# A change to a kernel

A Trainium2 kernel in raw Bass. Each change is traced through the code before it is run; then its result is given, and at the end why.

## The inputs

From the reference program:

~~~python
kernel_name = 'mk_gnn_preln_d1_gnn_r8_5a7bb6'
~~~

The reference program's inputs, by name, type and shape:

~~~text
x: float32 [12500, 16]
src: int32 [400000]
dst: int32 [400000]
edge_attr_8: float32 [400000, 8]
L0_gnn_edge_w: float32 [3, 8, 256]
L0_gnn_edge_b: float32 [3, 256]
L0_gnn_root_w: float32 [3, 16, 16]
L0_gnn_root_b: float32 [3, 16]
L0_gnn_bn_gamma: float32 [2, 16]
L0_gnn_bn_beta: float32 [2, 16]
L0_gnn_pred_w: float32 [16, 16]
L0_gnn_pred_b: float32 [16]
~~~

## The kernel

This version passes the check below. Parts that the changes do not touch are left out, as marked.

~~~python
from contextlib import ExitStack
import concourse.bass as bass
from concourse import mybir
P = 128
ALU = mybir.AluOpType
ACT = mybir.ActivationFunctionType
AX_X = mybir.AxisListType.X
F32 = mybir.dt.float32
F32R = mybir.dt.float32r
I16 = mybir.dt.int16
I32 = mybir.dt.int32
U8 = mybir.dt.uint8
TILES = 25
PICKED = 10
FETCHED = TILES - PICKED
FOLD = 4
FOLD_BITS = 2
BANKS = 4
SLOTS = 5
PAIR = 2
CUT = 13
ROUNDS = 4
QUAD = 4
PARTS = (slice(0, 5), slice(5, 10))
HALF = 5
KEYS = 3
TURNS = 3
BATCH = 3
BATCHES = 3
RESTS = {1: 2, 6: 0, 11: 1}
LEAD = (20, 10, 10)
TRIPLE = 3
WIN = 112
NODE_P = 125
ROOM = 4
SUB = 4
EPS = 1e-5
CREDIT = SLOTS
def gnn_kernel(nc, x, src, dst, edge_attr, edge_w, edge_b, root_w, root_b, gamma, beta, pred_w, pred_b, out):
    N, D = x.shape
    E, F = edge_attr.shape
    L = edge_w.shape[0]
    FD = F * D
    GE = P * TILES
    G = E // GE
    BODIES = G // SLOTS
    PER = N // NODE_P
    CHUNKS = PER // SUB
    CN = NODE_P * SUB
    WINDOWS = -(-N // WIN)
    assert E == G * GE and G == BODIES * SLOTS and FD == P and D * (F + 1) <= 512
    assert N == NODE_P * PER and PER == CHUNKS * SUB and CHUNKS % SLOTS == 0 and CN <= 512
    FINE = -(-N // (P * FOLD))
    SELW = FINE * D
    assert SELW <= 512
    table = nc.dram_tensor("node_table", [N, D], F32, kind="Internal").ap()
    keys = nc.dram_tensor("edge_keys", [G * PICKED, P], I16, kind="Internal").ap()
    def parts(a, tail=""):
        v = a.rearrange(f"(g e) {tail} -> g e {tail}", g=G)
        return [w.rearrange(f"g (p j) {tail} -> g p j {tail}", p=P)
                for w in (v[:, 0:P * FETCHED], v[:, P * FETCHED:GE])]
    src_f, src_p = parts(src)
    dst_f, dst_p = parts(dst)
    ea_f, ea_p = parts(edge_attr, "f")
    cols_f, cols_p = slice(0, FETCHED), slice(FETCHED, TILES)
    with ExitStack() as ctx:
        def sb(name, shape, dt=F32):
            return ctx.enter_context(nc.sbuf_tensor(name, shape, dt))
        def ps(name, shape):
            return ctx.enter_context(nc.psum_tensor(name, shape, F32))
        def sem(name):
            return ctx.enter_context(nc.semaphore(name))
        idx = [sb(f"idx{u}", [P, FETCHED], I32) for u in range(SLOTS)]
        ea = [sb(f"ea{u}", [P, TILES, F]) for u in range(SLOTS)]
        WIDTH = D + FD
        CUTS, WHOLES = CUT * WIDTH, (TILES - CUT) * WIDTH
        ROUND = CUTS // ROUNDS
        WHOLE, SPLIT = slice(0, TILES - CUT), slice(TILES - CUT, TILES)
        EARLY = BATCHES * BATCH
        LATE = slice(EARLY, TILES - CUT)
        assert EARLY <= WHOLE.stop <= FETCHED
        assert CUTS % ROUNDS == 0 and ROUND <= 512
        xbig = sb("xbig", [P, CUTS + PAIR * WHOLES])
        xs = xbig[:, 0:CUTS].rearrange("p (a b) -> p a b", b=WIDTH)
        row_room = sb("row_room", [P, max(WHOLES, PER * D)])
        rows = row_room[0:NODE_P, 0:PER * D].rearrange("p (m d) -> p m d", d=D)
        xw = [xbig[:, CUTS + i * WHOLES:CUTS + (i + 1) * WHOLES].rearrange("p (a b) -> p a b", b=WIDTH)
              for i in range(PAIR)]
        xw.append(row_room[:, 0:WHOLES].rearrange("p (a b) -> p a b", b=WIDTH))
        x_far = xbig[:, 0:CUTS + WHOLES].rearrange("p (a b) -> p a b", b=WIDTH)
        hot = [sb(f"hot{i}", [P, TILES, WIN], F32R) for i in range(PAIR)]
        cut_room = sb("cut_room", [P, max(CUTS, ROOM * SUB * NODE_P)])
        xcut = cut_room[:, 0:CUTS]
        xparts = sb("xparts", [P, 2, CUT, WIDTH], F32R)
# ... lines 95 to 105 left out
        NODES = FOLD * SELW
# ... lines 107 to 111 left out
        GP = G * PICKED
        USED = max(PER * D, NODES)
# ... lines 114 to 145 left out
        eps = sb("eps", [P, 1])
        z = sb("z", [WIN, D + FD])
        z_lower = sb("z_lower", [WIN, D + FD])
        zT = sb("zT", [P, QUAD, WIN])
        zxT = sb("zxT", [D, QUAD, WIN])
# ... lines 151 to 165 left out
        bn_t = sb("bn_t", [D, 1])
        bn_b = sb("bn_b", [D, 1])
        bn_diag = sb("bn_diag", [D, 2 * D])
        far_idx, far_ea, far_rel = (
            distance[i][:].rearrange("p a b -> p (a b)").bitcast(dt)[:, 0:n]
            for i, dt, n in ((0, I32, TILES), (1, F32, TILES * F), (2, F32, TILES)))
        far_ea = far_ea.rearrange("p (j f) -> p j f", f=F)
        far_col = sb("far_col", [P, 1])
        far_col_i = sb("far_col_i", [P, 1], I32)
        bank = [ps(f"bank{i}", [P, 512]) for i in range(8)]
        QUADS = -(-G // QUAD)
        assert QUAD * WIN <= 512
        p_z = bank[0][0:WIN, 0:D + FD]
        p_agg = bank[2][0:D, 0:QUAD * WIN].rearrange("d (q w) -> d q w", w=WIN)
        p_parts = bank[0][0:WIN, 0:2 * (D + FD)]
        Z_T = 2 * (D + FD)
        assert Z_T + 2 * WIN <= 512
        p_zT, p_zxT = bank[0][:, Z_T:Z_T + WIN], bank[0][0:D, Z_T + WIN:Z_T + 2 * WIN]
        p_cut = bank[1][:, 0:ROUND]
        p_sel = [bank[3 + i][:, 0:SELW] for i in range(BANKS)]
        p_t = [bank[i][0:NODE_P, 0:SUB * D].rearrange("p (m d) -> p m d", d=D) for i in range(TURNS)]
        WIDE = TILES * F
        assert PAIR * WIDE + WIN <= 512
        p_ea = [bank[7][:, i * WIDE:(i + 1) * WIDE].rearrange("p (j f) -> p j f", f=F) for i in range(PAIR)]
        p_col = bank[7][:, PAIR * WIDE:PAIR * WIDE + WIN]
        p_norm = bank[6][0:NODE_P, 0:2 * D]
        p_r = [bank[i][0:D, 0:CN].rearrange("d (m p) -> d m p", m=SUB) for i in range(TURNS, 2 * TURNS)]
        s_const = sem("const_loaded")
        s_dst = sem("dst_loaded")
        s_iota = sem("iota_done")
        s_v = sem("vector_step")
# ... lines 197 to 227 left out
        s_nodes = sem("nodes_split")
        s_dist = sem("distances_ready")
        s_low = sem("low_onehot_ready")
        s_pick = sem("tile_picked")
        s_taken = sem("pick_taken")
        s_mask = sem("masks_ready")
        s_xg = sem("picks_summed")
        s_xc = sem("rows_copied")
        s_ea = sem("features_in_psum")
        s_col = sem("columns_in_psum")
        s_hot = sem("onehot_ready")
        s_prod = sem("products_ready")
        s_early = sem("early_products_ready")
        s_batch = [[sem(f"batch{i}_gathered{u}") for u in range(SLOTS)] for i in range(BATCHES)]
        s_seg = sem("segments_summed")
        s_cut = sem("products_cut")
        s_upper = sem("upper_parts_set")
        s_round = sem("upper_round_in_psum")
        s_first_prod = sem("split_products_ready")
        s_lower = sem("lower_parts_set")
        s_zl = sem("lower_sums_copied")
        s_z = sem("sums_joined")
        s_T = sem("sums_transposed")
        s_zT = sem("transposed_copied")
        s_mm = sem("messages_ready")
        s_add = sem("messages_added")
        s_x = sem("x_loaded")
        s_out = sem("output_written")
        s_mark = sem("wait_passed")
        s_fgo = sem("far_group_begun")
        s_fload = sem("far_edges_loaded")
# ... lines 259 to 269 left out
        def chunk_of(c):
            return agg[:, 0:N].rearrange("d (p m) -> d m p", m=PER)[:, bass.ds(c * SUB, SUB), :]
        def run_of(c):
            return agg[:, c * CN:(c + 1) * CN].rearrange("d (m p) -> d m p", m=SUB)
        def bodies(eng):
            for b in range(BODIES):
                yield b, b == 0, b == BODIES - 1
        def node_chunks(eng, n0):
            for c in range(CHUNKS):
                yield c, c % SLOTS, n0 + c
        def quad_of(layer, g):
            return layer * QUADS + g // QUAD
        LATER = FETCHED - EARLY
        def batch_of(j, u):
            return s_batch[j // BATCH][u] if j < EARLY else s_gath[u]
        def land_first(eng, body, u, count):
            for i in range(BATCHES):
                some = min(BATCH, max(0, count - i * BATCH))
                if body * BATCH + some:
                    eng.wait_ge(s_batch[i][u], (body * BATCH + some) * 16)
            if body * LATER + max(0, count - EARLY):
                eng.wait_ge(s_gath[u], (body * LATER + max(0, count - EARLY)) * 16)
        def early_to(layer, g):
            return BATCHES * (sum(G - n for n in LEAD[:layer]) + max(0, g - LEAD[layer] + 1))
        def ends_quad(g):
            return g % QUAD == QUAD - 1 or g == G - 1
        def apart(eng):
            eng.sem_inc(s_mark, 1)
        FAR = WINDOWS - 1
        def farthest(eng):
            eng.wait_ge(s_flag, 1)
            return eng.value_load(far_i[0:1, 0:1], min_val=0, max_val=N)
        @block.sync
        def _(sp):
# ... lines 304 to 312 left out
            def write_table(layer):
                sp.wait_ge(s_rows, layer + 1)
                sp.dma_start(table.rearrange("(p m) d -> p m d", m=PER), rows).then_inc(s_table, 16)
                sp.wait_ge(s_table, layer * 16 + 16)
                sp.wait_ge(s_tail, layer + 1)
                whole = N // P
                by_block = table[0:whole * P, :].rearrange("(m p) d -> p m d", p=P)
                for k in range(FOLD):
                    count = len(range(k, whole, FOLD))
                    sp.dma_start(nodes_raw[:, k, 0:count, :], by_block[:, k::FOLD, :]).then_inc(s_nload, 16)
                sp.dma_start(nodes_raw[0:N - whole * P, whole % FOLD, whole // FOLD, :],
                             table[whole * P:N, :]).then_inc(s_nload, 16)
            def load_far(layer):
                with sp.Fori(0, G) as g:
                    n = layer * G + g
                    sp.wait_ge(s_fgo, n + 1)
                    for cols, of_src, of_ea in ((cols_f, src_f, ea_f), (cols_p, src_p, ea_p)):
                        sp.dma_start(far_idx[:, cols], of_src[bass.ds(g, 1), :, :]
                                     .rearrange("g p j -> (g p) j")).then_inc(s_fload, 16)
                        sp.dma_start(far_ea[:, cols, :], of_ea[bass.ds(g, 1), :, :, :]
                                     .rearrange("g p j f -> (g p) j f")).then_inc(s_fload, 16)
            def load_edges(layer, b, u):
                sp.wait_ge(s_prod, layer * G + b * SLOTS + (u + 1))
                early = early_to(layer, (b - 1) * SLOTS + u) if b else early_to(layer - 1, G - SLOTS + u) if layer else 0
                if early:
                    sp.wait_ge(s_early, early)
                g = bass.ds(b * SLOTS + u, 1)
                sp.dma_start(idx[u][:], src_f[g, :, :].rearrange("g p j -> (g p) j")).then_inc(s_idx[u], 16)
                sp.dma_start(ea[u][:, cols_f, :], ea_f[g, :, :, :]
                             .rearrange("g p j f -> (g p) j f")).then_inc(s_idx[u], 16)
                sp.dma_start(ea[u][:, cols_p, :], ea_p[g, :, :, :]
                             .rearrange("g p j f -> (g p) j f")).then_inc(s_idx[u], 16)
            def load_keys(layer, b, u):
                sp.wait_ge(s_keyd, 16)
                sp.wait_ge(s_low, (layer * G + b * SLOTS) * 2 + (2 * u + 2 * CREDIT - 2))
                sp.dma_start(
                    key[u % KEYS][:].rearrange("p t e -> p (t e)"),
                    keys[bass.ds((b * SLOTS + u) * PICKED, PICKED), :].rearrange("(a t) e -> a (t e)", a=1)
                    .to_broadcast([P, PICKED * P])).then_inc(s_key[u], 16)
            AHEAD = 2
            def load_others(layer):
                for u in range(AHEAD, SLOTS):
                    load_keys(layer, 0, u)
                for b in range(1, BODIES):
                    for u in range(SLOTS):
                        load_edges(layer, b, u)
                        load_keys(layer, b, u)
                far = farthest(sp)
                with sp.If(far > WIN - 1):
                    load_far(layer)
                sp.sem_inc(s_mark, 1)
# ... lines 364 to 383 left out
        def _(pool):
            pool.iota(col_i[:], [[1, P]], base=0, channel_multiplier=0).then_inc(s_iota, 1)
            pool.iota(row_i[:], [[0, 1]], base=0, channel_multiplier=1).then_inc(s_iota, 1)
            for k in range(FOLD):
                pool.iota(low_id_i[:, k:k + 1], [[0, 1]], base=k * P, channel_multiplier=1).then_inc(s_iota, 1)
            def gather_far(layer):
                with pool.Fori(0, G) as g:
                    pool.wait_ge(s_fload, (layer * G + g) * 64 + 64)
                    apart(pool)
                    for j in range(TILES):
                        pool.indirect_dma_start(
                            out=x_far[:, j, 0:D], out_offset=None, in_=table[:, :],
                            in_offset=bass.IndirectOffsetOnAxis(ap=far_idx[:, j:j + 1], axis=0),
                        ).then_inc(s_fgath, 16)
            def multiply(layer, g, i):
                if g >= LEAD[layer]:
                    k = layer * G + g
                    u = g % SLOTS
                    here = slice(i * BATCH, (i + 1) * BATCH)
                    pool.wait_ge(s_batch[i][u], (layer * BODIES + g // SLOTS + 1) * 16 * BATCH)
                    pool.wait_ge(s_seg, k + CREDIT - 2)
                    nc.gpsimd.tensor_tensor(
                        xw[k % TRIPLE][:, here, D:D + FD].rearrange("p j (f d) -> p j f d", d=D),
                        xg[u][:, here, :].unsqueeze(2).to_broadcast([P, BATCH, F, D]),
                        ea[u][:, here, :].unsqueeze(3).to_broadcast([P, BATCH, F, D]), ALU.mult).then_inc(s_early, 1)
            def gather(layer):
                pool.wait_ge(s_table, layer * 16 + 16)
                apart(pool)
                for b in range(BODIES):
                    for u in range(SLOTS):
                        pool.wait_ge(s_idx[u], (layer * BODIES + b) * 48 + 48)
                        pool.wait_ge(s_seg, layer * G + b * SLOTS + (u + 1))
                        apart(pool)
                        for j in range(FETCHED):
                            if j in RESTS:
                                multiply(layer, b * SLOTS + u - (RESTS[j] == BATCHES - 1), RESTS[j])
                                if b * SLOTS + u < LEAD[layer]:
                                    land_first(pool, layer * BODIES + b, u, j)
                            pool.indirect_dma_start(
                                out=xg[u][:, j, :], out_offset=None, in_=table[:, :],
                                in_offset=bass.IndirectOffsetOnAxis(ap=idx[u][:, j:j + 1], axis=0),
                            ).then_inc(batch_of(j, u), 16)
                multiply(layer, G - 1, BATCHES - 1)
                far = farthest(pool)
                with pool.If(far > WIN - 1):
                    gather_far(layer)
                pool.sem_inc(s_mark, 1)
            for layer in range(L):
                gather(layer)
        @block.vector
        def _(dve):
            steps = [0]
            def step(ins):
                steps[0] += 1
                ins.then_inc(s_v, 1)
                dve.wait_ge(s_v, steps[0])
            dve.sem_inc(s_dist, 1)
            for _ in range(2 * CREDIT):
                dve.sem_inc(s_low, 1)
            for _ in range(PICKED):
                dve.sem_inc(s_taken, 1)
            def clear_tail():
                nc.vector.memset(nodes_raw[:, :, N // (P * FOLD):FINE, :], 0.0).then_inc(s_tail, 1)
            for _ in range(CREDIT):
                dve.sem_inc(s_prod, 1)
                dve.sem_inc(s_add, 1)
                dve.sem_inc(s_node, 1)
# ... lines 451 to 500 left out
            def set_weights(layer):
                nc.vector.tensor_copy(w_now[:], w_all[:, bass.ds(layer, 1), :].rearrange("p l o -> p (l o)"))
                nc.vector.tensor_copy(eb_now[:], eb_all[:, bass.ds(layer, 1), :].rearrange("p l o -> p (l o)"))
                nc.vector.tensor_copy(rw_now[:], rw_all[:, bass.ds(layer, 1), :].rearrange("p l o -> p (l o)")
                                      ).then_inc(s_w, 1)
            def root_sums(layer):
                for c, u, n in node_chunks(dve, layer * 2 * CHUNKS):
                    dve.wait_ge(s_root, n + (1 + CREDIT))
                    nc.vector.tensor_scalar(run_of(c), p_r[u % TURNS], rb_all[:, bass.ds(layer, 1)], None,
                                            ALU.add).then_inc(s_node, 1)
                dve.wait_ge(s_node, (layer * 2 + 1) * CHUNKS + CREDIT)
                apart(dve)
            def segments_far(layer):
                with dve.Fori(0, G) as g:
# ... lines 515 to 519 left out
                    dve.wait_ge(s_fload, n * 64 + 64)
                    dve.wait_ge(s_fgath, n * (16 * TILES) + 16 * TILES)
                    products(x_far, x_far[:, :, 0:D], far_ea).then_inc(s_fprod, 1)
                    with dve.Fori(0, FAR) as w:
                        m = n * FAR + w
                        dve.wait_ge(s_fv, done + w * 3 + 1)
                        nc.vector.tensor_scalar(far_rel, far_rel, -float(WIN), None, ALU.add).then_inc(s_fv, 1)
                        nc.vector.tensor_scalar(far_col[:], far_col[:], float(WIN), float(N), ALU.add,
                                                ALU.min).then_inc(s_fv, 1)
                        dve.wait_ge(s_fv, done + w * 3 + 3)
                        onehots(hot[0], far_rel).then_inc(s_fhot, 1)
                        nc.vector.tensor_copy(far_col_i[:], far_col[:]).then_inc(s_fv, 1)
                        dve.wait_ge(s_fv, done + w * 3 + 4)
                        apart(dve)
                        base = dve.value_load(far_col_i[0:1, 0:1], min_val=0, max_val=N)
# ... lines 535 to 538 left out
                        apart(dve)
            def onehots(buf, rel):
                return nc.vector.tensor_tensor(
                    buf[:], p_col.unsqueeze(1).to_broadcast([P, TILES, WIN]),
                    rel.unsqueeze(2).to_broadcast([P, TILES, WIN]), ALU.is_equal)
            def products(buf, rows_of, features):
                tiles = buf.shape[1]
                xj = rows_of.unsqueeze(2).to_broadcast([P, tiles, F, D])
                ef = features.unsqueeze(3).to_broadcast([P, tiles, F, D])
                return nc.vector.tensor_tensor(
                    buf[:, :, D:D + FD].rearrange("p j (f d) -> p j f d", d=D), xj, ef, ALU.mult)
            def split_nodes(layer):
                dve.wait_ge(s_keyd, 16)
                dve.wait_ge(s_nload, (layer + 1) * (16 * (FOLD + 1)))
                nc.vector.tensor_scalar(nodes_cut.bitcast(I32), nodes_raw.bitcast(I32), -(1 << 12), None,
                                        ALU.bitwise_and).then_inc(s_split, 1)
                dve.wait_ge(s_split, layer + 1)
                upper, lower = (nodes[i][:].rearrange("p k d f -> p k f d") for i in (1, 0))
                nc.vector.tensor_copy(upper, nodes_cut)
                nc.vector.tensor_tensor(lower, nodes_raw, nodes_cut, ALU.subtract).then_inc(s_nodes, 1)
                dve.wait_ge(s_nodes, layer + 1)
            def compare_targets(layer, b, u):
                k = layer * G + b * SLOTS + u
                dve.wait_ge(s_seg, k + CREDIT - 1)
                rel = dst_rel[:, bass.ds(b * SLOTS + u, 1), :].rearrange("p g j -> p (g j)")
                onehots(hot[k % PAIR], rel).then_inc(s_hot, 1)
            def set_masks(layer, b, u):
                k = layer * G + b * SLOTS + u
                g = b * SLOTS + u
                dve.wait_ge(s_taken, k * PICKED)
                nc.vector.tensor_tensor(
                    mask[k % PAIR][:], p_col[:, 0:FINE].unsqueeze(1).to_broadcast([P, PICKED, FINE]),
                    fine[:, g * PICKED:(g + 1) * PICKED].unsqueeze(2).to_broadcast([P, PICKED, FINE]),
                    ALU.is_equal).then_inc(s_mask, 1)
            def take_picks(layer, b, u, half, lower_of=None):
# ... lines 574 to 577 left out
                for t in range(t0, t1):
                    dve.wait_ge(s_pick, k * PICKED + t + (1 + PICKED))
                    nc.vector.tensor_tensor(
                        spread[:, t - t0, :, :],
                        mask[k % PAIR][:, t, :].unsqueeze(1).to_broadcast([P, D, FINE]),
                        p_sel[t % BANKS].rearrange("p (d f) -> p d f", d=D), ALU.mult).then_inc(s_taken, 1)
                    if lower_of is not None and t < ROUNDS:
                        take_lower(lower_of, t)
                dve.wait_ge(s_taken, k * PICKED + (t1 + PICKED))
                nc.vector.tensor_reduce(xg[u % SLOTS][:, FETCHED + t0:FETCHED + t1, :],
                                        spread[:, 0:t1 - t0, :, :], AX_X, ALU.add).then_inc(s_xg, 1)
            def multiply_split(layer, b, u):
                k = layer * G + b * SLOTS + u
                body = layer * BODIES + b
                dve.wait_ge(s_ea, k + 1)
                dve.wait_ge(s_gath[u], (body + 1) * 16 * LATER)
                dve.wait_ge(s_xg, k * 2 + 2)
                if k:
                    dve.wait_ge(s_lower, ROUNDS * k)
                products(xs, xg[u][:, SPLIT, :], p_ea[k % PAIR][:, SPLIT, :]).then_inc(s_first_prod, 1)
            def multiply_whole(layer, b, u):
                k = layer * G + b * SLOTS + u
                body = layer * BODIES + b
                dve.wait_ge(s_gath[u], (body + 1) * 16 * LATER)
                dve.wait_ge(s_seg, k + CREDIT - 2)
                if b * SLOTS + u < LEAD[layer]:
                    for i in range(BATCHES):
                        dve.wait_ge(s_batch[i][u], (body + 1) * 16 * BATCH)
                    products(xw[k % TRIPLE], xg[u][:, WHOLE, :], p_ea[k % PAIR][:, WHOLE, :]).then_inc(s_prod, 1)
                else:
                    products(xw[k % TRIPLE][:, LATE, :], xg[u][:, LATE, :],
                             p_ea[k % PAIR][:, LATE, :]).then_inc(s_prod, 1)
            def cut_upper(k):
                dve.wait_ge(s_xc, 2 * k + 1)
                dve.wait_ge(s_first_prod, k + 1)
                if k:
                    dve.wait_ge(s_upper, k)
                nc.vector.tensor_scalar(xcut.bitcast(I32), xbig[:, 0:CUTS].bitcast(I32), -(1 << 12), None,
                                        ALU.bitwise_and).then_inc(s_cut, 1)
            def take_lower(k, r):
                here = slice(r * ROUND, (r + 1) * ROUND)
                lower = xparts[:, 1, :, :].rearrange("p a b -> p (a b)")
                dve.wait_ge(s_round, ROUNDS * k + r + 1)
                dve.wait_ge(s_seg, k + CREDIT)
                nc.vector.tensor_tensor(lower[:, here], xbig[:, here], p_cut, ALU.subtract).then_inc(s_lower, 1)
            def join(k):
                dve.wait_ge(s_zl, k + 1)
                nc.vector.tensor_tensor(z[:], z_lower[:], p_z, ALU.add).then_inc(s_z, 1)
            def add_quad(layer, g):
                group = range(g - g % QUAD, g + 1)
                bases = [dve.value_load(base_i[0:1, i:i + 1], min_val=0, max_val=N - 1) for i in group]
                dve.wait_ge(s_mm, quad_of(layer, g) + 1)
                for i, base in zip(group, bases):
                    here = agg[:, bass.ds(base, WIN)]
                    dve.wait_ge(s_add, layer * G + i + CREDIT)
                    nc.vector.tensor_tensor(here, here, p_agg[:, i % QUAD, :], ALU.add).then_inc(s_add, 1)
            def copy_features(layer, b, u):
                body = layer * BODIES + b + u // SLOTS
                k = layer * G + b * SLOTS + u
                u = u % SLOTS
                dve.wait_ge(s_idx[u], body * 48 + 48)
                dve.wait_ge(s_prod, k + CREDIT - 1)
                nc.vector.tensor_copy(p_ea[k % PAIR], ea[u][:]).then_inc(s_ea, 1)
            def segments(layer):
                copy_features(layer, 0, 0)
# ... lines 643 to 645 left out
                take_picks(layer, 0, 0, 1)
                for b, first, last in bodies(dve):
                    for u in range(SLOTS):
                        another = not (last and u == SLOTS - 1)
                        k = layer * G + b * SLOTS + u
                        multiply_split(layer, b, u)
# ... lines 652 to 668 left out
                add_quad(layer, G - 1)
                dve.wait_ge(s_add, layer * G + (G + CREDIT))
                apart(dve)
                far = farthest(dve)
# ... lines 673 to 681 left out
            BN_STEPS = 6
            for layer in range(L - 1):
                segments(layer)
                taken = [0]
                def link(ins):
                    taken[0] += 1
                    ins.then_inc(s_v, 1)
                    dve.wait_ge(s_v, layer * BN_STEPS + (steps[0] + taken[0]))
# ... lines 690 to 707 left out
                dve.wait_ge(s_norm, layer + 1)
                dve.wait_ge(s_node, (layer * 2 + 2) * CHUNKS + CREDIT)
                apart(dve)
                scale, shift = (p_norm[:, i * D:(i + 1) * D].unsqueeze(1).to_broadcast([NODE_P, PER, D])
# ... lines 712 to 722 left out
            for c, u, n in node_chunks(dve, (2 * L - 1) * CHUNKS):
                dve.wait_ge(s_root, n + (1 + CREDIT))
                nc.vector.tensor_tensor(rows[:, bass.ds(c * SUB, SUB), :], p_t[u % TURNS],
                                        x_nm[:, bass.ds(c * SUB, SUB), :], ALU.add).then_inc(s_node, 1)
            dve.wait_ge(s_node, 2 * L * CHUNKS + CREDIT)
            nc.vector.tensor_tensor(rows, rows, pb[:].unsqueeze(1).to_broadcast([NODE_P, PER, D]),
                                    ALU.add).then_inc(s_rows, 1)
        @block.scalar
        def _(act):
# ... lines 732 to 741 left out
                    c = cb * SLOTS + u
                    nc.scalar.activation(stage[u], rows[:, bass.ds(c * SUB, SUB), :], ACT.Copy).then_inc(s_stage, 1)
                for u in range(SLOTS):
                    c = cb * SLOTS + u
                    act.wait_ge(s_chT, cb * SLOTS + (u + 1))
                    nc.scalar.activation(chunk_of(c), p_r[u % TURNS], ACT.Copy).then_inc(s_first, 1)
            act.wait_ge(s_first, CHUNKS)
            def normed(number, function=ACT.Relu, chunk=run_of, **norm):
                for c, u, n in node_chunks(act, number * CHUNKS):
                    act.wait_ge(s_root, n + 1)
                    nc.scalar.activation(hT[u][:], chunk(c), function, **norm).then_inc(s_hT, 1)
            normed(0)
            def copy_lower(k):
                act.wait_ge(s_seg, k + (1 + CREDIT))
                nc.scalar.activation(z_lower[:], p_parts[:, D + FD:], ACT.Copy).then_inc(s_zl, 1)
            def copy_upper(k):
                act.wait_ge(s_cut, k + 1)
                nc.scalar.activation(xparts[:, 0, :, :].rearrange("p a b -> p (a b)"), xcut, ACT.Copy)
                for r in range(ROUNDS):
                    if k + r:
                        act.wait_ge(s_lower, ROUNDS * k + r)
                    last = nc.scalar.activation(p_cut, xcut[:, r * ROUND:(r + 1) * ROUND], ACT.Copy)
                    last.then_inc(s_round, 1)
                act.wait_ge(s_round, ROUNDS * k + ROUNDS)
                act.sem_inc(s_upper, 1)
            def copy_transposed(s_trans, count, s_copied, place=0):
                act.wait_ge(s_trans, count)
                nc.scalar.activation(zT[:, place, :], p_zT, ACT.Copy)
                nc.scalar.activation(zxT[:, place, :], p_zxT, ACT.Copy).then_inc(s_copied, 1)
            def copy_sums(layer, g):
                if g % QUAD == 0 and layer + g:
                    act.wait_ge(s_mm, quad_of(layer, g))
                copy_transposed(s_T, layer * G + g + 1, s_zT, g % QUAD)
            def copy_segments_far(layer):
                with act.Fori(0, G) as g:
                    with act.Fori(0, FAR) as w:
                        m = (layer * G + g) * FAR + w
                        act.wait_ge(s_fseg, m + 1)
                        nc.scalar.activation(z[:], p_z, ACT.Copy).then_inc(s_fz, 1)
                        copy_transposed(s_fT, m + 1, s_fzT)
            def compare_keys(layer, b, u, half):
                body = layer * BODIES + b + u // SLOTS
                k = layer * G + b * SLOTS + u
                u = u % SLOTS
                tiles = PARTS[half]
                act.wait_ge(s_key[u], body * 16 + 16)
                act.wait_ge(s_pick, k * PICKED + tiles.stop)
                before = k * (4 * FOLD) + half * 2 * FOLD
                act.wait_ge(s_dist, before + 1)
                for f in range(FOLD):
                    nc.scalar.activation(distance[f][:, 0:tiles.stop - tiles.start, :], key[u % KEYS][:, tiles, :], ACT.Abs,
                                         bias=low_id[:, f:f + 1]).then_inc(s_dist, 1)
                for f in range(FOLD):
                    act.wait_ge(s_dist, before + f + 2)
                    nc.scalar.activation(low_hot[:, f, tiles, :], distance[f][:, 0:tiles.stop - tiles.start, :], ACT.Relu,
                                                bias=one[:], scale=-1.0).then_inc(s_dist, 1)
                act.wait_ge(s_dist, before + 2 * FOLD + 1)
                act.sem_inc(s_low, 1)
            def copy_rows(layer, b, u):
                k = layer * G + b * SLOTS + u
                act.wait_ge(s_gath[u], (layer * BODIES + b + 1) * 16 * LATER)
                act.wait_ge(s_xg, k * 2 + 2)
                if k:
                    act.wait_ge(s_lower, ROUNDS * k)
                nc.scalar.activation(xs[:, :, 0:D], xg[u][:, SPLIT, :], ACT.Copy).then_inc(s_xc, 1)
            def copy_other_rows(layer, b, u):
                k = layer * G + b * SLOTS + u
                for i in range(BATCHES):
                    act.wait_ge(s_batch[i][u], (layer * BODIES + b + 1) * 16 * BATCH)
                act.wait_ge(s_gath[u], (layer * BODIES + b + 1) * 16 * LATER)
                act.wait_ge(s_seg, k + CREDIT - 2)
                nc.scalar.activation(xw[k % TRIPLE][:, :, 0:D], xg[u][:, WHOLE, :], ACT.Copy).then_inc(s_xc, 1)
            def copy_segments(layer):
                for u, half in ((0, 0), (0, 1), (1, 0), (1, 1)):
                    compare_keys(layer, 0, u, half)
                for b, first, last in bodies(act):
                    for u in range(SLOTS):
                        k = layer * G + b * SLOTS + u
                        copy_rows(layer, b, u)
                        if not (first and u == 0):
                            copy_lower(k - 1)
                        copy_other_rows(layer, b, u)
                        copy_upper(k)
                        if not (first and u == 0):
                            copy_sums(layer, b * SLOTS + u - 1)
                        if not (last and u >= SLOTS - 2):
                            compare_keys(layer, b, u + 2, 0)
                            compare_keys(layer, b, u + 2, 1)
                copy_lower(layer * G + (G - 1))
                copy_sums(layer, G - 1)
                far = farthest(act)
                with act.If(far > WIN - 1):
                    copy_segments_far(layer)
                act.sem_inc(s_mark, 1)
            for layer in range(L - 1):
                copy_segments(layer)
                for c, u, n in node_chunks(act, (layer * 2 + 1) * CHUNKS):
                    act.wait_ge(s_root, n + (1 + CREDIT))
                    nc.scalar.activation(rows[:, bass.ds(c * SUB, SUB), :], p_t[u % TURNS], ACT.Copy).then_inc(s_node, 1)
                act.wait_ge(s_var, layer + 2)
# ... lines 842 to 846 left out
            normed(2 * L - 1, chunk=chunk_of)
        @block.tensor
        def _(pe):
            for _ in range(PICKED):
                pe.sem_inc(s_pick, 1)
            for _ in range(CREDIT):
                pe.sem_inc(s_root, 1)
                pe.sem_inc(s_seg, 1)
            pe.wait_ge(s_ident, 1)
            pe.wait_ge(s_keyf, 1)
            flat = key_f.rearrange("p g j -> p (g j)")
            for c in range(PICKED):
                if c >= 2:
                    pe.wait_ge(s_key16, c - 1)
                nc.tensor.transpose(bank[c % 2][0:G, 0:P], flat[:, c * G:(c + 1) * G], ident[:]).then_inc(s_keyT, 1)
            def find_bases():
                pe.wait_ge(s_key16, PICKED)
                pe.wait_ge(s_base, 1)
                nc.tensor.transpose(bank[0][0:G, 0:P], low_p[:], ident[:]).then_inc(s_baseT, 1)
                pe.wait_ge(s_base, 2)
                nc.tensor.matmul(bank[1][:, 0:G], ones[0:G, :], low_d[:], start=True, stop=True).then_inc(s_baseT, 1)
                pe.wait_ge(s_base, 3)
                nc.tensor.transpose(bank[0][0:1, 0:P], far_p[:], ident[:]).then_inc(s_baseT, 1)
            for cb in range(CHUNKS // SLOTS):
                if cb == CHUNKS // SLOTS - 2:
                    find_bases()
                for u in range(SLOTS):
                    pe.wait_ge(s_stage, cb * SLOTS + (u + 1))
                    if u >= TURNS:
                        pe.wait_ge(s_first, cb * SLOTS + (u - TURNS + 1))
                    for m in range(SUB):
                        last = nc.tensor.transpose(p_r[u % TURNS][:, m, :], stage[u][:, m, :],
                                                   ident[0:NODE_P, 0:NODE_P])
                    last.then_inc(s_chT, 1)
            pe.wait_ge(s_first, CHUNKS)
            def root_products(layer):
                pe.wait_ge(s_w, layer + 1)
                apart(pe)
                for c, u, n in node_chunks(pe, layer * 2 * CHUNKS):
                    pe.wait_ge(s_hT, layer * CHUNKS + c + 1)
                    pe.wait_ge(s_node, n + (CREDIT - 1))
                    apart(pe)
                    nc.tensor.matmul(p_r[u % TURNS], rw_now[:], hT[u][:], start=True, stop=True).then_inc(s_root, 1)
            root_products(0)
            def sum_tiles(wholes, onehots):
                first, last = SPLIT.start, TILES - 1
                for j in (*range(first, last), *range(first), last):
                    ends = dict(start=j == first, stop=j == last)
                    if j >= first:
                        done = nc.tensor.matmul(p_parts, onehots[:, j, :],
                                                xparts[:, :, j - first, :], **ends)
                    else:
                        nc.tensor.matmul(p_z, onehots[:, j, :].bitcast(F32), wholes[:, j, :], **ends)
                return done
            def sum_tiles_far(products, onehots):
                for j in range(TILES):
                    last = nc.tensor.matmul(p_z, onehots[:, j, :].bitcast(F32), products[:, j, :],
                                            start=j == 0, stop=j == TILES - 1)
                return last
            def transpose_sums():
                nc.tensor.transpose(p_zT, z[:, D:D + FD], ident[0:WIN, 0:WIN])
                return nc.tensor.transpose(p_zxT, z[:, 0:D], ident[0:WIN, 0:WIN])
            def messages(count=1):
                to = p_agg[:, 0:count, :].rearrange("d q w -> d (q w)")
                nc.tensor.matmul(to, w_now[:], zT[:, 0:count, :].rearrange("p q w -> p (q w)"), start=True, stop=False)
                return nc.tensor.matmul(to, eb_now[:], zxT[:, 0:count, :].rearrange("d q w -> d (q w)"),
                                        start=False, stop=True)
            def segment_sums_far(layer):
                with pe.Fori(0, G) as g:
                    pe.wait_ge(s_fprod, layer * G + g + 1)
                    apart(pe)
                    with pe.Fori(0, FAR) as w:
                        m = (layer * G + g) * FAR + w
                        pe.wait_ge(s_fhot, m + 1)
                        sum_tiles_far(x_far, hot[0]).then_inc(s_fseg, 1)
                        pe.wait_ge(s_fz, m + 1)
                        transpose_sums().then_inc(s_fT, 1)
                        pe.wait_ge(s_fzT, m + 1)
                        messages().then_inc(s_fmm, 1)
            def pick(layer, b, u, t):
                k = layer * G + b * SLOTS + u
                for half, tiles in enumerate(PARTS):
                    if t == tiles.start:
                        pe.wait_ge(s_low, k * 2 + (half + 1 + 2 * CREDIT))
                before = t - BANKS if t >= BANKS else max(range(t, PICKED, BANKS)) - PICKED
                pe.wait_ge(s_taken, k * PICKED + (before + 1 + PICKED))
                for f in range(FOLD):
                    for i in (1, 0):
                        last = nc.tensor.matmul(
                            p_sel[t % BANKS], low_hot[:, f, t, :],
                            nodes[i][:, f, :, :].rearrange("p d f -> p (d f)"),
                            start=(f, i) == (0, 1), stop=(f, i) == (FOLD - 1, 0))
                last.then_inc(s_pick, 1)
            def transposes_of(k):
                pe.wait_ge(s_z, k + 1)
                transpose_sums().then_inc(s_T, 1)
            def messages_of(layer, g):
                count = g % QUAD + 1
                pe.wait_ge(s_zT, layer * G + g + 1)
                pe.wait_ge(s_add, layer * G + g - count + 1 + CREDIT)
                messages(count).then_inc(s_mm, 1)
            def segment_sums(layer):
                pe.wait_ge(s_nodes, layer + 1)
                apart(pe)
                pe.wait_ge(s_node, (layer * 2 + 1) * CHUNKS + CREDIT)
                apart(pe)
                for t in range(PICKED):
                    pick(layer, 0, 0, t)
                for b, first, last in bodies(pe):
                    for u in range(SLOTS):
                        k = layer * G + b * SLOTS + u
                        for t in range(PICKED):
                            if not (last and u == SLOTS - 1):
                                pick(layer, b, u + 1, t)
                            if t == 4 and not (first and u == 0):
                                transposes_of(k - 1)
                            if t == 7 and not (first and u == 0) and ends_quad(b * SLOTS + u - 1):
                                messages_of(layer, b * SLOTS + u - 1)
                        pe.wait_ge(s_hot, k + 1)
                        pe.wait_ge(s_xc, 2 * k + 2)
                        pe.wait_ge(s_prod, k + (1 + CREDIT))
                        if b * SLOTS + u >= LEAD[layer]:
                            pe.wait_ge(s_early, early_to(layer, b * SLOTS + u))
                        pe.wait_ge(s_upper, k + 1)
                        pe.wait_ge(s_lower, ROUNDS * k + ROUNDS)
                        if k:
                            pe.wait_ge(s_zT, k)
                        sum_tiles(xw[k % TRIPLE], hot[k % PAIR]).then_inc(s_seg, 1)
                transposes_of(layer * G + (G - 1))
                messages_of(layer, G - 1)
                far = farthest(pe)
                with pe.If(far > WIN - 1):
                    segment_sums_far(layer)
                pe.sem_inc(s_mark, 1)
            for layer in range(L - 1):
                segment_sums(layer)
                pe.wait_ge(s_sum, layer + 1)
                for c, u, n in node_chunks(pe, (layer * 2 + 1) * CHUNKS):
                    pe.wait_ge(s_node, n + (CREDIT - 1))
                    apart(pe)
                    for m in range(SUB):
                        last = nc.tensor.transpose(p_t[u % TURNS][:, m, :], chunk_of(c)[:, m, :], ident[0:D, 0:D])
                    last.then_inc(s_root, 1)
                pe.wait_ge(s_diag, layer + 1)
                apart(pe)
                nc.tensor.matmul(p_norm, ones[0:D, 0:NODE_P], bn_diag[:], start=True, stop=True).then_inc(s_norm, 1)
                root_products(layer + 1)
            segment_sums(L - 1)
            for c, u, n in node_chunks(pe, (2 * L - 1) * CHUNKS):
                pe.wait_ge(s_hT, L * CHUNKS + c + 1)
                pe.wait_ge(s_node, n + (CREDIT - 1))
                apart(pe)
                for m in range(SUB):
                    last = nc.tensor.matmul(p_t[u % TURNS][:, m, :], hT[u][:, m, :], pw[:], start=True, stop=True)
                last.then_inc(s_root, 1)
def kernel(**inputs):
    import numpy as _np
# ... lines 1004 to 1012 left out
    }
    nc = _bacc.Bacc("TRN2", target_bir_lowering=False, num_devices=1)
    arrays, args = {}, []
    for name, a in laid.items():
        a = _np.ascontiguousarray(a)
        arrays[f"in_{name}"] = a
        args.append(nc.dram_tensor(f"in_{name}", a.shape, _mybir.dt.from_np(a.dtype), kind="ExternalInput").ap())
    o = nc.dram_tensor("out_x", w["x"].shape, _mybir.dt.float32, kind="ExternalOutput").ap()
    gnn_kernel(nc, *args, o)
    r = _run(nc, [arrays], core_ids=[0])
    return r.results[0]["out_x"]
~~~

## The check

Each version is built for the chip and then run in the instruction-level simulator with its race detector on. The run must end, and the outputs must be finite and agree with the reference within bounds. A version can fail by a data race, a semaphore race, a deadlock, NaN or inf, wrong values, a read of memory that it has not written, or a refusal by the build. The simulator fills memory that was never written with NaN and refuses most reads of bytes that still belong to an earlier tile. The race detector takes semaphore waits and drains, with what follows from them, as order. Queue order serves between TensorE's matmuls and transposes, except in the row-tile case below; on another engine it does not order a compute instruction's write after an earlier compute instruction's read, whatever the distance. It also counts as data races, when nothing orders them, two engines on one PSUM bank and 32-partition quadrant, reads included; two matmuls from different row tiles of one tiling mode into one bank and quadrant; and two Pool instructions in which different Q7 cores both read or both write the same 16 partitions, the cores being counted from each operand's start partition. A wait on an engine's compute instruction covers its earlier compute instructions. Most reads of SBUF or PSUM bytes last written under another tensor's name are refused, padding included.

## Change 1, to the kernel above

~~~diff
--- before.py
+++ after.py
@@ -30,6 +30,7 @@
 RESTS = {1: 2, 6: 0, 11: 1}
 LEAD = (20, 10, 10)
 TRIPLE = 3
+MIDDLE = 4
 WIN = 112
 NODE_P = 125
 ROOM = 4
@@ -178,6 +179,7 @@
         p_z = bank[0][0:WIN, 0:D + FD]
         p_agg = bank[2][0:D, 0:QUAD * WIN].rearrange("d (q w) -> d q w", w=WIN)
         p_parts = bank[0][0:WIN, 0:2 * (D + FD)]
+        p_part = [p_parts[:, i * (D + FD):(i + 1) * (D + FD)] for i in range(2)]
         Z_T = 2 * (D + FD)
         assert Z_T + 2 * WIN <= 512
         p_zT, p_zxT = bank[0][:, Z_T:Z_T + WIN], bank[0][0:D, Z_T + WIN:Z_T + 2 * WIN]
@@ -240,6 +242,7 @@
         s_early = sem("early_products_ready")
         s_batch = [[sem(f"batch{i}_gathered{u}") for u in range(SLOTS)] for i in range(BATCHES)]
         s_seg = sem("segments_summed")
+        s_whole = sem("whole_tiles_summed")
         s_cut = sem("products_cut")
         s_upper = sem("upper_parts_set")
         s_round = sem("upper_round_in_psum")
@@ -401,7 +404,8 @@
                     u = g % SLOTS
                     here = slice(i * BATCH, (i + 1) * BATCH)
                     pool.wait_ge(s_batch[i][u], (layer * BODIES + g // SLOTS + 1) * 16 * BATCH)
-                    pool.wait_ge(s_seg, k + CREDIT - 2)
+                    if k >= TRIPLE:
+                        pool.wait_ge(s_whole, k - TRIPLE + 1)
                     nc.gpsimd.tensor_tensor(
                         xw[k % TRIPLE][:, here, D:D + FD].rearrange("p j (f d) -> p j f d", d=D),
                         xg[u][:, here, :].unsqueeze(2).to_broadcast([P, BATCH, F, D]),
@@ -599,7 +603,8 @@
                 k = layer * G + b * SLOTS + u
                 body = layer * BODIES + b
                 dve.wait_ge(s_gath[u], (body + 1) * 16 * LATER)
-                dve.wait_ge(s_seg, k + CREDIT - 2)
+                if k >= TRIPLE:
+                    dve.wait_ge(s_whole, k - TRIPLE + 1)
                 if b * SLOTS + u < LEAD[layer]:
                     for i in range(BATCHES):
                         dve.wait_ge(s_batch[i][u], (body + 1) * 16 * BATCH)
@@ -754,7 +759,8 @@
             def copy_lower(k):
                 act.wait_ge(s_seg, k + (1 + CREDIT))
                 nc.scalar.activation(z_lower[:], p_parts[:, D + FD:], ACT.Copy).then_inc(s_zl, 1)
-            def copy_upper(k):
+            def copy_upper(layer, g):
+                k = layer * G + g
                 act.wait_ge(s_cut, k + 1)
                 nc.scalar.activation(xparts[:, 0, :, :].rearrange("p a b -> p (a b)"), xcut, ACT.Copy)
                 for r in range(ROUNDS):
@@ -762,6 +768,8 @@
                         act.wait_ge(s_lower, ROUNDS * k + r)
                     last = nc.scalar.activation(p_cut, xcut[:, r * ROUND:(r + 1) * ROUND], ACT.Copy)
                     last.then_inc(s_round, 1)
+                    if r == 2 and g:
+                        copy_sums(layer, g - 1)
                 act.wait_ge(s_round, ROUNDS * k + ROUNDS)
                 act.sem_inc(s_upper, 1)
             def copy_transposed(s_trans, count, s_copied, place=0):
@@ -809,7 +817,8 @@
                 for i in range(BATCHES):
                     act.wait_ge(s_batch[i][u], (layer * BODIES + b + 1) * 16 * BATCH)
                 act.wait_ge(s_gath[u], (layer * BODIES + b + 1) * 16 * LATER)
-                act.wait_ge(s_seg, k + CREDIT - 2)
+                if k >= TRIPLE:
+                    act.wait_ge(s_whole, k - TRIPLE + 1)
                 nc.scalar.activation(xw[k % TRIPLE][:, :, 0:D], xg[u][:, WHOLE, :], ACT.Copy).then_inc(s_xc, 1)
             def copy_segments(layer):
                 for u, half in ((0, 0), (0, 1), (1, 0), (1, 1)):
@@ -821,9 +830,7 @@
                         if not (first and u == 0):
                             copy_lower(k - 1)
                         copy_other_rows(layer, b, u)
-                        copy_upper(k)
-                        if not (first and u == 0):
-                            copy_sums(layer, b * SLOTS + u - 1)
+                        copy_upper(layer, b * SLOTS + u)
                         if not (last and u >= SLOTS - 2):
                             compare_keys(layer, b, u + 2, 0)
                             compare_keys(layer, b, u + 2, 1)
@@ -888,16 +895,19 @@
                     apart(pe)
                     nc.tensor.matmul(p_r[u % TURNS], rw_now[:], hT[u][:], start=True, stop=True).then_inc(s_root, 1)
             root_products(0)
-            def sum_tiles(wholes, onehots):
-                first, last = SPLIT.start, TILES - 1
-                for j in (*range(first, last), *range(first), last):
-                    ends = dict(start=j == first, stop=j == last)
-                    if j >= first:
-                        done = nc.tensor.matmul(p_parts, onehots[:, j, :],
-                                                xparts[:, :, j - first, :], **ends)
-                    else:
-                        nc.tensor.matmul(p_z, onehots[:, j, :].bitcast(F32), wholes[:, j, :], **ends)
-                return done
+            def sum_wholes(wholes, onehots):
+                for j in range(WHOLE.stop):
+                    last = nc.tensor.matmul(p_z, onehots[:, j, :].bitcast(F32), wholes[:, j, :],
+                                            start=j == 0, stop=False)
+                return last
+            def sum_splits(onehots):
+                first = SPLIT.start
+                for i in range(2):
+                    nc.tensor.matmul(p_part[i], onehots[:, first, :], xparts[:, i, 0, :], start=False, stop=False)
+                for j in range(first + 1, TILES):
+                    last = nc.tensor.matmul(p_parts, onehots[:, j, :], xparts[:, :, j - first, :],
+                                            start=False, stop=j == TILES - 1)
+                return last
             def sum_tiles_far(products, onehots):
                 for j in range(TILES):
                     last = nc.tensor.matmul(p_z, onehots[:, j, :].bitcast(F32), products[:, j, :],
@@ -945,6 +955,16 @@
                 pe.wait_ge(s_zT, layer * G + g + 1)
                 pe.wait_ge(s_add, layer * G + g - count + 1 + CREDIT)
                 messages(count).then_inc(s_mm, 1)
+            def wholes_of(layer, g):
+                k = layer * G + g
+                pe.wait_ge(s_hot, k + 1)
+                pe.wait_ge(s_xc, 2 * k + 2)
+                pe.wait_ge(s_prod, k + (1 + CREDIT))
+                if g >= LEAD[layer]:
+                    pe.wait_ge(s_early, early_to(layer, g))
+                if k:
+                    pe.wait_ge(s_zT, k)
+                sum_wholes(xw[k % TRIPLE], hot[k % PAIR]).then_inc(s_whole, 1)
             def segment_sums(layer):
                 pe.wait_ge(s_nodes, layer + 1)
                 apart(pe)
@@ -958,20 +978,15 @@
                         for t in range(PICKED):
                             if not (last and u == SLOTS - 1):
                                 pick(layer, b, u + 1, t)
-                            if t == 4 and not (first and u == 0):
+                            if t == 3 and not (first and u == 0):
                                 transposes_of(k - 1)
                             if t == 7 and not (first and u == 0) and ends_quad(b * SLOTS + u - 1):
                                 messages_of(layer, b * SLOTS + u - 1)
-                        pe.wait_ge(s_hot, k + 1)
-                        pe.wait_ge(s_xc, 2 * k + 2)
-                        pe.wait_ge(s_prod, k + (1 + CREDIT))
-                        if b * SLOTS + u >= LEAD[layer]:
-                            pe.wait_ge(s_early, early_to(layer, b * SLOTS + u))
+                            if t == MIDDLE:
+                                wholes_of(layer, b * SLOTS + u)
                         pe.wait_ge(s_upper, k + 1)
                         pe.wait_ge(s_lower, ROUNDS * k + ROUNDS)
-                        if k:
-                            pe.wait_ge(s_zT, k)
-                        sum_tiles(xw[k % TRIPLE], hot[k % PAIR]).then_inc(s_seg, 1)
+                        sum_splits(hot[k % PAIR]).then_inc(s_seg, 1)
                 transposes_of(layer * G + (G - 1))
                 messages_of(layer, G - 1)
                 far = farthest(pe)
~~~

### Trace

1. Hunks in order.
   - `MIDDLE = 4`.
   - `p_part`: two views of bank 0, columns 0:D+FD and D+FD:2(D+FD).
   - New semaphore `s_whole`.
   - Pool `multiply`: `s_seg` wait becomes `s_whole >= k-2` for k>=3, guarding `xw`.
   - DVE `multiply_whole`: same replacement.
   - ACT `copy_upper` takes layer and g, and calls `copy_sums(layer, g-1)` after round 2.
   - ACT `copy_other_rows`: same replacement as Pool and DVE.
   - ACT `copy_segments`: the later `copy_sums` call goes.
   - PE `sum_tiles` becomes `sum_wholes` and `sum_splits`, both on bank 0.
   - New `wholes_of`, with the waits on `s_hot`, `s_xc`, `s_prod`, `s_early`, `s_zT`.
   - PE `segment_sums`: transposes move from t=4 to t=3, wholes run at t=4, splits after t=9.

2. Semaphore arithmetic for the `xw` slot. The wait is `s_whole, k - TRIPLE + 1`, and `s_whole` has no credits. At k=3 it needs 1, so group 0's whole tiles are summed. At k=20 it needs 18, so groups 0 to 17 are done, and 17%3 = 20%3 = 2. The old wait at k=3 was `s_seg` 6, which is 5 credits plus one group. At k=2 the old wait was 5, met by the credits alone, so skipping k<3 drops nothing. The increment sits on the last matmul of `sum_wholes`; the Trainium skill's TensorE page says matmuls complete in program order, so every read of the slot is covered. `sum_splits` reads no `xw`.

3. Did the removed `s_seg` waits guard other bytes? ACT's `copy_lower(k-1)` still waits for `s_seg` k+5 before `copy_other_rows`, and before the rewrite of `xparts` upper. The `xg[u]` overwrite in `gather` keeps its own `s_seg` wait. `take_lower` keeps `s_seg, k + CREDIT`. `compare_targets` keeps `s_seg, k + CREDIT - 1`, so `hot[k%2]` is not rewritten until the splits of k-2 are done. In a later layer the third slot shares `row_room` with `rows`; its first writers wait for gathers, which follow `s_table`, so the table DMA has already read `rows`. Nothing else hung on the removed waits.

4. Written bits in bank 0. `sum_wholes` has `start=j == 0` on `p_z`. By the PSUM page, this clears the bits of the entire 2 KiB bank on the quadrants written; WIN=112 touches all four. Tiles 0 to 11 accumulate in part 0. Then `p_part[0]` with `start=False` adds, its bits being set, and `p_part[1]` with `start=False` overwrites, its bits being clear, then sets them. Tiles 14 to 24 add into both halves. That is 12 whole tiles, the two half matmuls for tile 13-1=12, and tiles 13 to 24. The count needs correcting: `SPLIT.start` is 25-13=12, so the loop after the pair runs 13 to 24, twelve tiles. All 25 are summed once.

5. Could a PE transpose into bank 0 fall between wholes(k) and splits(k) and clear those bits? After t=4 PE issues picks 5 to 9 into banks 3 to 6 and `messages_of` at t=7 into bank 2. `transposes_of(k-1)` was issued at t=3, before the wholes, and `transposes_of(k)` comes in the next iteration or after the loop. The far sums come after the last group. Bank 0 stays undisturbed.

6. Bank 0 against its readers. Wholes(k) waits for `s_zT >= k`. That increment is on ACT's second transposed copy of group k-1, after `s_T` k, after `s_z` k (join read `p_z`), after `s_zl` k (the copy of the lower half). All reads of k-1 therefore precede the new early write. The next readers of sums wait for `s_seg`, `s_zl`, `s_z` or `s_T` of group k. `transposes_of(k-1)` at t=3 still waits for `s_z`, and the earlier `p_zT` was copied before wholes(k-1). At k=0 of a new layer, `s_zT` k is met by the trailing `copy_sums`, and `p_t` reads of bank 0 precede `rows`, the table and `s_nodes`. For layer 0 the reader of the base transposes is partly unseen.

7. Does ACT's moved copy close a cycle? Take k=1. ACT issues rounds 0, 1, 2; round 2 needs `s_lower` 4+2, from `take_lower(1,1)`, after pick 1 of group 2. ACT then waits for `s_T` 1. PE issues picks 0 to 3: pick 3 has before = 7-10 = -3, so only the previous group's pick must be taken. Transposes then wait for `s_z` 1. After the copy, round 3 lets `take_lower(1,3)` pass. Pick 4 needs pick 0 taken, which DVE does before `take_lower(1,0)`. This closes provided `join(0)` stands before the fourth lower step on DVE. Its place is in the left out lines of `segments`.

8. Do PE's earlier waits close a cycle? Wholes(k) needs `s_prod` of k before pick 5. By the printed waits `multiply_whole(k)` needs gathers and wholes(k-3), nothing from picks 5 to 9. `s_hot` needs splits(k-2), and `s_xc` 2k+2 comes before `copy_upper(k)` on ACT. MIDDLE=4 issues all of half 0, `slice(0, 5)`, first, so DVE may finish half 0 beforehand. Whether DVE calls `multiply_whole`, or an `add_quad`, in an order that needs pick 5 or the messages at t=7 first is left out; no cycle is visible.

9. Pool. `multiply(k, 2)` runs in the gather of k+1, whose `s_seg` wait is k+2 with 5 credits, so groups to k-4 are done. `s_early` for k then needs only wholes(k-3). No loop through wholes(k).

10. ACT details. `zT[:, place]` at place 0 waits for `s_mm`; group 5 copies sums of 4 and needs quad 0's messages, issued in group 4 at t=7. The two bank 1 accesses keep their `s_round` and `s_lower` handshake. `s_upper` still follows `s_round` 4k+4. `s_whole` is raised by PE alone.

11. Operand legality: `xparts[:, i, 0, :]` is a contiguous F32R row of D+FD against an F32R one-hot, inside one bank. The mixed types in one group existed in the printed earlier loop, and the skill's rules make accumulation depend on bits, not on which type opened it.

12. Weighing: the riskiest new access is the early whole-tile write into bank 0, closed by `pe.wait_ge(s_zT, k)`; the second half's opening with `start=False` is closed by `start=j == 0` on the same bank. The remaining doubt is a deadlock through the unseen DVE order. The printed lines point to a pass.

Verdict before the run: it passes the check (chance of passing: 78 in 100).

### Result

The version passed the check.

## Why change 1 passed

A near version failed with a data race:

~~~text
PsumBankConflict: PSUM bank conflict (core 0): Activation READ(bank0) and the earlier PE WRITE(bank0) both use PSUM bank 0, partitions 0-31, and nothing orders them: the earlier instruction is PE instruction #378 and engine Activation is only synchronized with PE instructions through #366.
Prior Instruction I-78519 :  PE Matmult out=[dt.float32@bank0_set:[[512, 112], [1, 144]]] in=[dt.float32@xbig_set+5184:[[5328, 128], [1, 144]], dt.float32@hot1_set+1232:[[2800, 128], [1, 112]]] start_tensor_calc=False stop_tensor_calc=False tile_size=(128, 128) tile_position=(0, 0)  update:S[whole_tiles_summed]++1
[cut]
~~~

From that version to this one (the hunks that bear on the fault; 4 others are left out):

~~~diff
--- before.py
+++ after.py
@@ -963,5 +964,5 @@
                     pe.wait_ge(s_early, early_to(layer, g))
                 if k:
-                    pe.wait_ge(s_z, k)
+                    pe.wait_ge(s_zT, k)
                 sum_wholes(xw[k % TRIPLE], hot[k % PAIR]).then_inc(s_whole, 1)
             def segment_sums(layer):
@@ -986,6 +987,4 @@
                         pe.wait_ge(s_upper, k + 1)
                         pe.wait_ge(s_lower, ROUNDS * k + ROUNDS)
-                        if k:
-                            pe.wait_ge(s_zT, k)
                         sum_splits(hot[k % PAIR]).then_inc(s_seg, 1)
                 transposes_of(layer * G + (G - 1))
~~~

The easiest place to break is bank 0. `sum_wholes` now writes `p_z` during the picks, soon after ACT has to copy `p_zT` and `p_zxT` of the previous group from the same bank. `pe.wait_ge(s_zT, k)` in `wholes_of` orders them, because `s_zT` is raised by ACT's second transposed copy.

The near version waited there on `s_z, k`. That shows only that `join` is done, which comes before the transposes and their copies. Its `s_zT` wait stood before `sum_splits`, too late for the whole tiles. The message names a PE matmul from `xbig_set+5184` with `hot1_set+1232`. With WIDTH 144, `xw[1]` starts at 3600 and tile 11 adds 1584; 11 * 112 is 1232. So it is the last whole tile of a group in slot 1, fitting k = 1, with the `whole_tiles_summed` update. The ACT read is not printed in full; it is likely a copy of group 0's transposes.

The rule, in the check and in the PSUM page, is that two engines on one bank and quadrant must be ordered, whatever the columns.

The sums survive because `start=j == 0` clears the whole bank's bits. `p_part[1]` then overwrites with `start=False`, and no transpose falls between.

On a chip. No chip run of this version is shown, and a pass in the simulator leaves that open.

The trace in hindsight. The forecast was right, and step 6 decided it: `s_zT` k follows every ACT and DVE read of the previous group's bank 0. Step 4 closes the accumulation.

Step 4 says "Tiles 14 to 24 add into both halves"; the loop runs 13 to 24, twelve tiles, as the step itself then corrects. Step 6 says "At k=0 of a new layer"; there k is layer * G, and only the group index is 0, so the `s_zT` wait is issued.

Steps 7 and 8 rested on left-out lines of `segments` for the place of `join` and the DVE order. The pass settles that no deadlock arises there in the simulator. It also settles, for the simulator, step 6's doubt about the base transposes.

To carry over. When a matmul group is split so that part of it is issued earlier, check that the wait before the early part covers the other engines' last reads of that PSUM bank, including copies of other columns. Check also that no `first_mm` matmul or transpose into the bank falls between the parts.
